# A change to a kernel

A Trainium2 kernel in raw Bass. Each change is traced through the code before it is run; then its result is given, and at the end why.

## The inputs

From the reference program:

~~~python
kernel_name = 'mk_gps_d1_gnn_r32_48c606'
~~~

The reference program's inputs, by name, type and shape:

~~~text
x: float32 [3125, 256]
src: int32 [50000]
dst: int32 [50000]
L0_gnn_W: float32 [256, 256]
L0_gnn_b: float32 [256]
L0_gnn_a_src: float32 [1, 8, 32]
L0_gnn_a_trg: float32 [1, 8, 32]
L0_mix_w_qkv: float32 [768, 256, 5]
L0_mix_bn_gamma: float32 [768]
L0_mix_bn_beta: float32 [768]
L0_mix_w_dw: float32 [768, 1, 5]
L0_mix_w_pw: float32 [768, 32, 1]
L0_mix_w_res: float32 [256, 512, 1]
L0_mix_b_res: float32 [256]
L0_ffn_Wr: float32 [256, 8]
L0_ffn_br: float32 [8]
L0_ffn_W1: float32 [8, 256, 256]
L0_ffn_b1: float32 [8, 256]
L0_ffn_g1: float32 [8, 256]
L0_ffn_be1: float32 [8, 256]
L0_ffn_m1: float32 [8, 256]
L0_ffn_v1: float32 [8, 256]
L0_ffn_W2: float32 [8, 256, 256]
L0_ffn_b2: float32 [8, 256]
L0_ffn_g2: float32 [8, 256]
L0_ffn_be2: float32 [8, 256]
L0_ffn_m2: float32 [8, 256]
L0_ffn_v2: float32 [8, 256]
L0_ffn_Wo: float32 [8, 256, 256]
L0_ffn_bo: float32 [8, 256]
~~~

## The kernel

This version passes the check below. Parts that the changes do not touch are left out, as marked.

~~~python
import math
from contextlib import ExitStack
import numpy as np
import concourse.bass as bass
from concourse import mybir
F32 = mybir.dt.float32
F32R = mybir.dt.float32r
BF16 = mybir.dt.bfloat16
I32 = mybir.dt.int32
I16 = mybir.dt.int16
ALU = mybir.AluOpType
ACT = mybir.ActivationFunctionType
# ... lines 13 to 20 left out
NT = -(-N // P)
# ... lines 22 to 38 left out
NG = -(-E // EG)
# ... lines 40 to 49 left out
MIX0 = 2
# ... lines 51 to 54 left out
BLOCKS = 7
BLOCK_TILES = [NT // BLOCKS + (i < NT % BLOCKS) for i in range(BLOCKS)]
FIRST_TILE = [sum(BLOCK_TILES[:b]) for b in range(BLOCKS)]
STEPS = [(e, i) for i in range(BLOCKS) for e in range(2)] + [(e, i) for e in range(2, NX) for i in range(BLOCKS)]
RAMP = 2 * BLOCKS
SHARE = RAMP + 1
FIRST_STEP = {e: STEPS.index((e, 0)) for e in range(NX)}
LAST_STEP = {e: STEPS.index((e, BLOCKS - 1)) for e in range(NX)}
SPLIT = {FIRST_STEP[e] - 2 + m: (e, m) for e in range(2, NX) for m in range(3)}
HALVES = [[(t, min(2, FIRST_TILE[b] + BLOCK_TILES[b] - t)) for t in range(FIRST_TILE[b], FIRST_TILE[b] + BLOCK_TILES[b], 2)]
          for b in range(BLOCKS)]
# ... lines 66 to 87 left out
def program(nc, a, out):
    with ExitStack() as ctx:
# ... lines 90 to 97 left out
        bank = [ctx.enter_context(nc.psum_tensor(f"bank{i}", [P, 512], F32)) for i in range(8)]
        b_q, b_k, b_v, b_o, b_z, b_hte = bank[:6]
        b_seg = bank[6:8]
        with ExitStack() as late:
# ... lines 102 to 117 left out
            odd_ = [late_sb(f"odd{i}", KC * MAXB) for i in range(2)]
# ... lines 119 to 229 left out
        S = ohf[1][:, 0:2 * XP].rearrange("p (k n) -> p k n", k=KC)
# ... lines 231 to 237 left out
        names = ("rstd f0 inv_f0 n2 n t0 t1 t2 fsq no2 rs nf2 ff scale nb").split()
        nd = {k: nodes[:, i, :] for i, k in enumerate(names)}
        s = {}
        for names_ in (
# ... lines 242 to 249 left out
            "dstb_free win_tmp win_ready hte_ready z_part z_done zl_ready exp_done msg_ready",
# ... lines 251 to 285 left out
        def _(sp):
# ... lines 287 to 335 left out
            for g in range(2, NG):
                if g == NT + MIX0 + 4:
# ... lines 338 to 342 left out
                if g == NT + MIX0 + 4:
# ... lines 344 to 352 left out
            for b in range(2, BLOCKS):
# ... lines 354 to 359 left out
            full = (NX - 1) * BLOCKS
            for b in range(BLOCKS - 1):
# ... lines 362 to 372 left out
        def _(pool):
# ... lines 374 to 401 left out
            def gather(grp):
                slot, t = grp % SLOTS, grp - LEAD - MIX0
# ... lines 404 to 421 left out
        def _(act):
# ... lines 423 to 450 left out
            def exponentials(g):
# ... lines 452 to 457 left out
                A.activation(exps(par, ch), zed[par][:, 0:ch, :], ACT.Exp, bias=negc[:, 0:1]).then_inc(s["exp_done"], 1)
# ... lines 459 to 514 left out
            for g in range(NG):
                t = g - MIX0
# ... lines 517 to 530 left out
                if g == NA + MIX0 + 1:
                    act.wait_ge(s["rsq_in"], 5)
                    scale_in(slice(0, NA))
                if NA + MIX0 + 2 <= g < NA + MIX0 + 2 + NA // 2:
                    for i in range(2):
                        norms(2 * (g - NA - MIX0 - 2) + i)
                if g == NT + MIX0:
                    act.wait_ge(s["rsq_in"], 6)
                    scale_in(slice(NA, NT))
                if g == NT + MIX0 + 1:
# ... lines 541 to 549 left out
                if g == NT + MIX0 + 2:
# ... lines 551 to 554 left out
                    for tt in range(FIRST_TILE[2]):
                        scaled(tt)
                if g == NT + MIX0 + 3:
                    for tt in range(FIRST_TILE[2], NT):
                        scaled(tt)
                if g == NG - 2:
                    for e in range(2):
                        for m in range(3):
                            split_weights(e, m)
            def rstd(i):
                first_, n = PIECES[i]
                act.wait_ge(s["rstd_in"], i + 1)
                cols = slice(first_, first_ + n)
                chain.link(A.activation(nd["t2"][:, cols], nd["t1"][:, cols], ACT.Ln))
                A.activation(nd["rstd"][:, cols], nd["t2"][:, cols], ACT.Exp, scale=-0.5).then_inc(s["rstd_out"], 1)
            def norm2(i):
                first_, n = PIECES[i]
                act.wait_ge(s["xs2_in"], i + 1)
                for t in range(first_, first_ + n):
                    A.activation(ACC[:, t, 0:F].rearrange("p (c n) -> p c n", c=KC), mixed[:, t], ACT.Identity,
                                 bias=nd["nb"][:, t:t + 1], scale=nd["rstd"][:, t:t + 1]).then_inc(s["xs2_ready"], 1)
            def features2(t, n, half):
                act.wait_ge(s["tr2_done"], t + n)
                A.copy(FRH[:, :, t * P:(t + n) * P].rearrange("p k (t n) -> p k t n", n=P),
                       bank[6 + half][:, 0:n * F].rearrange("p (t k n) -> p k t n", k=KC, n=P)).then_inc(s["frh_ready"], n)
            def softmax(b):
                act.wait_ge(s["sm_in"], b + 1)
                tiles = slice(FIRST_TILE[b], FIRST_TILE[b] + BLOCK_TILES[b])
                A.activation(gate[:, tiles, :], gate[:, tiles, :], ACT.Exp).then_inc(s["sm_out"], 1)
            def hidden(n, layer):
                (e, b), par = STEPS[n], n % 2
                cols = columns(b)
                mm, done, hi, lo = (s[f"h{layer + 1}_{x}"] for x in ("mm", "r", "hi", "lo"))
                for m in range(KC):
                    act.wait_ge(mm, n * KC + m + 1)
                    if m == 0:
                        need(act, lo, n)
                    j = e * KC + m
                    A.activation(hid[layer][:, m, 0:cols], bank[2 * layer + m][:, 0:cols], ACT.Relu, bias=faff[:, 2 * layer + 1, j:j + 1],
                                 scale=faff[:, 2 * layer, j:j + 1]).then_inc(done, 1)
                if layer == 0:
                    need(act, s["h2_mm"], (n - 1) * KC)
                else:
                    need(act, s["y_mm"], n - 1)
                act.wait_ge(done, n * KC + KC)
                A.copy(hidh[layer][par][:, :, 0:cols], hid[layer][:, :, 0:cols]).then_inc(hi, 1)
            def features_of(b):
                for half, (t, n) in enumerate(HALVES[b]):
                    features2(t, n, half)
            rstd(0)
            norm2(0)
            rstd(1)
            features2(*HALVES[0][0], 0)
            norm2(1)
            features2(*HALVES[0][1], 1)
            hidden(0, 0)
            rstd(2)
            norm2(2)
            features_of(1)
            total = NX * BLOCKS
            for n in range(total):
                b, odd = divmod(n, 2)
# ... lines 617 to 629 stand in the diff
                hidden(n, 1)
                if n == SHARE - 2:
                    act.wait_ge(s["gates"], BLOCKS)
                    A.copy(g3[:, :, 0:NX].bitcast(F32R), gate[:, :, :])
                    A.copy(g3[:, :, 2 * NX:3 * NX].bitcast(F32R), gate[:, :, :])
                    act.wait_ge(s["bo_in"], 16 * 3 * STRIPS)
                    A.copy(bo_hi.bitcast(F32R), bo_raw).then_inc(s["g3_hi"], 1)
                if n == SHARE:
                    act.wait_ge(s["gt_tr"], 1)
                    A.copy(gT3[:, 0:4 * P], bank[6][:, 0:4 * P])
                    A.copy(gT3[:, 4 * P:6 * P], bank[7][:, 0:2 * P])
                    A.copy(gT3[0:STRIP, 6 * P:7 * P], bank[7][0:STRIP, 2 * P:3 * P]).then_inc(s["gt_ready"], 1)
            act.wait_ge(s["y_tile"], 2)
            store(act, NT - 2, 0, P, "out_act")
            act.wait_ge(s["y_tile"], 3)
            store(act, NT - 1, EVEN_ROWS, LASTN, "out_act")
        @block.tensor
        def _(pe):
            T = nc.tensor
            pe.wait_ge(s["wa_ready"], 2)
            for k in range(KC):
                for c in range(KC):
                    T.matmul(b_z[:, k * 2 * H:(k + 1) * 2 * H], wT[:, c, k * P:(k + 1) * P], ablk[:, c, :], start=(c == 0), stop=(c == KC - 1))
            for c in range(KC):
                ins = T.matmul(b_z[:, 64:64 + 2 * H], bcolb[:, c, :], ablk[:, c, :], start=(c == 0), stop=(c == KC - 1))
            ins.then_inc(s["wa_mm"], 1)
            pe.wait_ge(s["idn"], 1)
            def turn(t):
                pe.wait_ge(s["xs_ready"], t + 1)
                need(pe, s["fs_ready"], t - 1)
                for c in range(KC):
                    ins = T.transpose(bank[t % 2][:, c * P:(c + 1) * P], x_in[:, t, c * P:(c + 1) * P], ident[:, :])
                ins.then_inc(s["tr_done"], 1)
            def project(t):
                pe.wait_ge(s["fs_ready"], t + 1)
                need(pe, s["hp_ready"], t - 3)
                for c in range(KC):
                    ins = T.matmul(bank[2 + t % 4][:, 0:HW], FM[:, c, t * P:(t + 1) * P], wx[:, c, :], start=(c == 0), stop=(c == KC - 1))
                ins.then_inc(s["proj_mm"], 1)
            pe.wait_ge(s["wx_ready"], 2)
            turn(0)
            turn(1)
            for t in range(NT):
                project(t)
                if t + 2 < NT:
                    turn(t + 2)
            pe.wait_ge(s["hp_ready"], NT)
            pe.wait_ge(s["consts"], 7)
            T.matmul(b_o[:, 0:F], avg[:, :], x_in[:, 0, 0:F], start=True, stop=True)
            for k in range(KC):
                ins = T.matmul(b_o[:, F + k:F + k + 1], x_in[:, 0, k * P:(k + 1) * P], avg[:, 0:1], start=True, stop=True)
            ins.then_inc(s["k_mm"], 1)
            pe.wait_ge(s["cm_in"], 1)
            T.transpose(b_hte[0:2, 0:P], mx2[:, 0:2], ident[:, :]).then_inc(s["cm_tr"], 1)
            pe.wait_ge(s["cm_red"], 1)
            T.matmul(b_hte[:, 256:257], ones[0:2, :], mxr[:, :], start=True, stop=True).then_inc(s["cm_mm"], 1)
            def covariance(tiles):
                for t in tiles:
                    pe.wait_ge(s["shifted"], t + 1)
                    rows = P if t < NT - 1 else LASTN
                    for m in range(KC):
# ... lines 691 to 792 left out
            for g in range(1, NG):
                t = g - MIX0
# ... lines 795 to 826 left out
            def scores(b):
                pe.wait_ge(s["frl_ready"], FIRST_TILE[b] + BLOCK_TILES[b])
                if b == 0:
                    pe.wait_ge(s["wr_lo"], 1)
                for j, t in enumerate(tiles_of(b)):
                    rows = slice(t * P, (t + 1) * P)
                    o = bank[7][:, j * 2 * NX:(j + 1) * 2 * NX]
                    for k in range(KC):
                        T.matmul(o, FRH[:, k, rows], wr2[:, k, :], start=(k == 0), stop=False)
                    for k in range(KC):
                        ins = T.matmul(o[:, 0:NX], FRL[:, k, rows], wrh[:, k, :], start=False, stop=(k == KC - 1))
                ins.then_inc(s["lg_mm"], 1)
# ... lines 839 to 909 left out
            scores(0)
            total = NX * BLOCKS
            for n in range(total):
                b, odd = divmod(n, 2)
                if n + 1 < total:
                    first(n + 1)
                if odd and b + 1 < BLOCKS:
                    scores(b + 1)
# ... lines 918 to 920 left out
                if not odd and 0 < b < BLOCKS - 1:
# ... lines 922 to 930 left out
        def _(dve):
# ... lines 932 to 971 left out
            link(V.reciprocal(nd["rstd"], nd["t0"]))
            newton(nd["rstd"], nd["t1"], nd["t0"])
            link(V.tensor_tensor(nd["t0"], nd["rstd"], nd["rstd"], ALU.mult))
# ... lines 975 to 997 left out
            link(V.tensor_tensor(nd["scale"], nd["rstd"], nd["f0"], ALU.mult))
# ... lines 999 to 1066 left out
            turns_b = dve.alloc_register("dve_extra_b")
            dve.reg_mov(turns_a, 0)
            dve.reg_mov(turns_b, 0)
            tile_of, more_of = {}, {}
            def load_window(g):
                _, values = nc.values_load_multi_w_load_instructions(tab[0:1, g, :], engines=[mybir.EngineType.DVE], min_val=0, max_val=NT - 1,
                                                                          skip_runtime_bounds_check_because="targets are node numbers")
                tile_of[g], more_of[g] = values
            def drained(ins):
                dve.drain()
            def halves(tile):
                return [hst3[:, bass.ds(tile + i, 1), :, :].rearrange("p a j h -> p (a j h)") for i in range(2)]
            def window(g):
                par = g % 2
                load_window(g)
                lower, upper = halves(tile_of[g])
                need(dve, s["win_ready"], g)
                V.tensor_scalar(htmp[:, :], upper, below[:, g:g + 1], None, ALU.mult).then_inc(s["win_tmp"], 1)
                dve.wait_ge(dstl[par] if g >= 2 else dstf[g], 16 * max(1, g // 2))
                edges = CHUNKS[g] * P
                V.tensor_scalar(ohT[par][:, 0:edges], dstb[par][:, 0:edges], target[:, g:g + 1], None, ALU.is_equal)
                dve.wait_ge(s["win_tmp"], g + 1)
                V.scalar_tensor_tensor(out=hsel[par][:, :], in0=lower, scalar=above[:, g:g + 1], in1=htmp[:, :],
                                       op0=ALU.mult, op1=ALU.add).then_inc(s["win_ready"], 1)
            def parts_of(ch):
                return b_hte[:, 0:ch * PARTS * H].rearrange("p (c j h) -> p c h j", c=ch, j=PARTS)
            def scores(g):
                ch, par = CHUNKS[g], g % 2
                z = zed[par][:, 0:ch, :]
                dve.wait_ge(gath[g % SLOTS], sum(16 * CHUNKS[i] for i in range(g % SLOTS, g + 1, SLOTS)))
                dve.wait_ge(s["hte_ready"], g + 1)
                V.tensor_reduce(z, parts_of(ch), AX.X, ALU.add).then_inc(s["z_part"], 1)
                dve.wait_ge(s["z_part"], g + 1)
                V.tensor_tensor(z, z, G[g % SLOTS][:, 0:ch, F:ROW], ALU.add).then_inc(s["z_done"], 1)
                more = more_of[g]
                with dve.If(more > 0):
                    V.memset(dcur[:, 0:1], 0.0)
                    with dve.Fori(1, more + 1) as w:
                        done = dve.snap(turns_a)
                        tile = nc.s_assert_within(dve.snap(tile_of[g] + w), 0, NT - 1,
                                                  skip_runtime_bounds_check_because="a group's last window starts at or before its last target")
                        lower, upper = halves(tile)
                        dve.drain()
                        V.tensor_scalar(dcur[:, 0:1], dcur[:, 0:1], float(P), None, ALU.add)
                        dve.drain()
                        V.tensor_tensor(dcur[:, 1:2], target[:, g:g + 1], dcur[:, 0:1], ALU.add)
                        V.tensor_scalar(htmp[:, :], upper, below[:, g:g + 1], None, ALU.mult)
                        dve.drain()
                        V.tensor_scalar(ohT[par][:, 0:ch * P], dstb[par][:, 0:ch * P], dcur[:, 1:2], None, ALU.is_equal)
                        V.scalar_tensor_tensor(out=hsel[par][:, :], in0=lower, scalar=above[:, g:g + 1], in1=htmp[:, :],
                                               op0=ALU.mult, op1=ALU.add).then_inc(s["xoT"], 1)
                        dve.wait_ge(s["xhte"], done + 1)
                        V.tensor_reduce(zmore[:, 0:ch, :], parts_of(ch), AX.X, ALU.add)
                        dve.drain()
                        V.tensor_tensor(z, z, zmore[:, 0:ch, :], ALU.add)
                        dve.drain()
                        dve.reg_add(turns_a, turns_a, 1)
                dve.wait_ge(s["z_done"], g + 1)
                V.scalar_tensor_tensor(out=z, in0=z, scalar=SLOPE, in1=z, op0=ALU.mult, op1=ALU.max).then_inc(s["zl_ready"], 1)
                V.sem_inc(s["dstb_free"], 1)
            def onehot(out_, keys, par, ch):
                return V.tensor_tensor(out_, keys[:, :, None].broadcast_to([P, ch, P]),
# ... lines 1129 to 1135 stand in the diff
                parts = [(P, slice(0, EC))] if CHUNKS[g] == EC else [(P, slice(0, REST)), (PART, slice(REST, REST + 1))]
                for rows, cs in parts:
                    ins = V.tensor_tensor(mxe[0:rows, cs, :], mxe[0:rows, cs, :], exps(par)[0:rows, cs, :], ALU.max)
                return ins
            def messages(g):
                ch, par = CHUNKS[g], g % 2
                if g < NG - 1:
                    largest_weights(g)
                m3 = G[g % SLOTS][:, 0:ch, 0:F].rearrange("p c (h d) -> p c h d", h=H)
                V.tensor_tensor(m3, m3, exps(par, ch)[:, :, :, None].broadcast_to([P, ch, H, DH]), ALU.mult).then_inc(s["msg_ready"], 1)
            def accumulate(g, tile):
                for part, mask in ((tile, above), (tile + 1, below)):
                    rows = ACC[:, bass.ds(part, 1), :].rearrange("p a f -> p (a f)")
                    ins = V.scalar_tensor_tensor(out=rows, in0=b_seg[g % 2][:, 0:ROW], scalar=mask[:, g:g + 1], in1=rows, op0=ALU.mult, op1=ALU.add)
                return ins
            def window_key(out_, offset, column_, order):
                order(V.scalar_tensor_tensor(out=out_, in0=offset, scalar=0.0, in1=column_, op0=ALU.is_ge, op1=ALU.mult))
                order(V.scalar_tensor_tensor(out=out_, in0=offset, scalar=float(P), in1=out_, op0=ALU.is_lt, op1=ALU.mult))
                order(V.tensor_scalar(out_, out_, -1.0, None, ALU.add))
            def collect(g):
                ch, par = CHUNKS[g], g % 2
                tile, more = tile_of.pop(g), more_of.pop(g)
                need(dve, s["acc_done"], g)
                dve.wait_ge(s["seg_ready"], g + 1)
                accumulate(g, tile).then_inc(s["acc_done"], 1)
                with dve.If(more > 0):
                    V.memset(dcur[:, 0:1], 0.0)
                    with dve.Fori(1, more + 1) as w:
                        done = dve.snap(turns_b)
                        later = nc.s_assert_within(dve.snap(tile + w), 0, NT - 1,
                                                   skip_runtime_bounds_check_because="a group's last window starts at or before its last target")
                        dve.drain()
                        V.tensor_scalar(dcur[:, 0:1], dcur[:, 0:1], float(P), None, ALU.add)
                        dve.drain()
                        V.tensor_scalar(xtmp[:, :], dst_f[:, g, :], dcur[:, 0:1], None, ALU.subtract)
                        dve.drain()
                        window_key(xkey[:, :], xtmp[:, :], mod_f[:, g, :], drained)
                        onehot(oh[par][:, 0:ch, :], xkey[:, 0:ch], par, ch).then_inc(s["xoh"], 1)
                        dve.wait_ge(s["xseg"], done + 1)
                        accumulate(g, later)
                        dve.drain()
                        dve.reg_add(turns_b, turns_b, 1)
                V.sem_inc(s["g_free"], 1)
            window(0)
            shift(range(CUT, NT))
            link(V.tensor_tensor(dst_f[:, :, :], dst_f[:, :, :], first_f[:, :, None].broadcast_to([P, NG, EC]), ALU.subtract))
            link(V.tensor_scalar(mod_f[:, :, :], mod_f[:, :, :], 1.0, None, ALU.add))
            window_key(key[:, :, :], dst_f[:, :, :], mod_f[:, :, :], link)
            link(V.memset(mxe[:, :, :], 0.0))
            window(1)
            scores(0)
            targets_of(0)
            messages(0)
            dve.wait_ge(s["w_mix"], 80)
            dve.wait_ge(s["sw_mm"], 1)
            V.tensor_scalar(dk[:, :, 0], S[:, :, F], 1.0 / N, None, ALU.mult)
            for m in range(KC):
                V.tensor_tensor(prod[:, m, 0:512], wqkv[:, m, 0:512], bank[2 + m][:, 0:512], ALU.mult)
                ins = V.tensor_tensor(prod[:, m, 512:C2], wqkv[:, m, 512:C2], bank[m][:, 0:C2 - 512], ALU.mult)
            ins.then_inc(s["prod_ready"], 1)
            for q in range(P // 32):
# ... lines 1197 to 1211 left out
            link(V.tensor_reduce(tiny[0:LASTN, 2:3], exs[0:LASTN, NT - 1, :], AX.X, ALU.max))
            scores(1)
            window(2)
            targets_of(1)
            dve.wait_ge(s["var_mm"], 1)
            dz = b_o[:, 8:8 + 2 * MC:2]
            kz = b_o[:, 9:9 + 2 * MC:2]
            link(V.tensor_copy(baff[:, 0, :], dz))
            link(V.tensor_tensor(baff[:, 1, :], baff[:, 0, :], kz, ALU.add))
            link(V.tensor_tensor(baff[:, 0, :], baff[:, 0, :], baff[:, 0, :], ALU.mult))
            link(V.scalar_tensor_tensor(out=tiny[:, 6:12], in0=b_o[:, 0:MC], scalar=1.0 / N, in1=baff[:, 0, :], op0=ALU.mult, op1=ALU.subtract))
            link(V.tensor_scalar(tiny[:, 6:12], tiny[:, 6:12], 0.0, BN_EPS, ALU.max, ALU.add))
            V.tensor_copy(baff[:, 0, :], tiny[:, 6:12]).then_inc(s["rsq_in"], 1)
            dve.wait_ge(s["rsq_out"], 4)
            newton(tiny[:, 18:24], tiny[:, 6:12], tiny[:, 12:18])
            link(V.tensor_tensor(baff[:, 0, :], tiny[:, 18:24], mixvec[:, 0, :], ALU.mult))
            link(V.tensor_tensor(tiny[:, 12:18], baff[:, 0, :], baff[:, 1, :], ALU.mult))
            V.tensor_tensor(baff[:, 1, :], mixvec[:, 1, :], tiny[:, 12:18], ALU.subtract).then_inc(s["baff_ready"], 1)
            A2 = ATANH_MAX ** 2
            def mix(t):
                par = t % 2
                dve.wait_ge(s["u_evac"], 3 * t + 3)
                link(V.tensor_reduce(tiny[:, 0:1], sq3[par][:, :], AX.X, ALU.add))
                V.tensor_scalar(nd["fsq"][:, t:t + 1], tiny[:, 0:1], A2, None, ALU.max).then_inc(s["fsq_ready"], 1)
                link(V.tensor_reduce(ksum[:, :], kbuf[par].rearrange("p (g d) -> p g d", d=32), AX.X, ALU.add))
                V.scalar_tensor_tensor(out=qbuf[par].rearrange("p (g d) -> p g d", d=32), in0=b_q[:, :].rearrange("p (g d) -> p g d", d=32),
                                       scalar=0.0, in1=ksum[:, :, None].broadcast_to([P, 16, 32]), op0=ALU.max, op1=ALU.mult).then_inc(s["qk_ready"], 1)
            def ratio(t):
                par = t % 2
                y = b_k[:, :]
                dve.wait_ge(s["eps_ready"], t + 1)
                link(V.tensor_tensor(b_v[:, :], b_v[:, :], kbuf[par], ALU.mult))
                link(V.tensor_tensor(vbuf[par], vbuf[par], y, ALU.mult))
                link(V.scalar_tensor_tensor(out=vbuf[par], in0=vbuf[par], scalar=-2.0, in1=y, op0=ALU.add, op1=ALU.mult))
                link(V.tensor_tensor(b_v[:, :], vbuf[par], b_v[:, :], ALU.mult))
                V.scalar_tensor_tensor(out=qbuf[par], in0=b_v[:, :], scalar=-1.0, in1=qbuf[par], op0=ALU.mult, op1=ALU.mult).then_inc(s["o_ready"], 1)
            def with_bias(t):
                V.scalar_tensor_tensor(out=mixed[:, t], in0=mixed[:, t], scalar=nd["rs"][:, t:t + 1], in1=bres[:, :].rearrange("p (c n) -> p c n", c=KC),
                                       op0=ALU.mult, op1=ALU.add).then_inc(s["ft_ready"], 1)
            def add_rows(b):
                n = BLOCK_TILES[b]
                partial = FIRST_TILE[b] + n == NT
                m = mixed[:, FIRST_TILE[b]:FIRST_TILE[b] + n]
                dve.wait_ge(s["scaled"], FIRST_TILE[b] + n)
                dve.wait_ge(x_back[b % 2], 16 * (b // 2 + 1 + partial))
                V.tensor_tensor(m, m, xst[b % 2][:, 0:n, :].rearrange("p t (c n) -> p t c n", c=KC), ALU.add).then_inc(s["rows_added"], 1)
            def scale_in(tiles):
                dve.wait_ge(s["no2_ready"], tiles.stop)
                V.tensor_scalar(nd["t0"][:, tiles], nd["no2"][:, tiles], MIN_NORM ** 2, None, ALU.max).then_inc(s["rsq_in"], 1)
            def scale_out(tiles):
                rs, fsq = nd["rs"][:, tiles], nd["fsq"][:, tiles]
                newton(rs, nd["t0"][:, tiles], nd["t1"][:, tiles])
                link(V.reciprocal(fsq, fsq))
                link(V.tensor_scalar(fsq, fsq, A2, None, ALU.mult))
                link(V.tensor_scalar(rs, rs, ATANH_MAX, None, ALU.mult))
                link(V.tensor_tensor(rs, rs, fsq, ALU.min))
                dve.wait_ge(s["mixed_ready"], tiles.stop)
            for g in range(1, NG):
                t = g - MIX0
                if g == NT + MIX0 + 1:
                    scale_in(slice(NA, NT))
                if g == NT + MIX0 + 2:
                    dve.wait_ge(s["nf2_ready"], NT)
                    V.tensor_scalar(nd["t0"], nd["nf2"], MIN_NORM ** 2, None, ALU.max).then_inc(s["th_in"], 1)
                if g == NG - 1:
                    link(largest_weights(g))
                    link(V.tensor_reduce(tiny[:, 0:1], mxe[:, :, :], AX.XY, ALU.max))
                    V.tensor_reduce(mx2[:, 0:1], tiny[:, 0:3], AX.X, ALU.max).then_inc(s["mx_tr"], 1)
                messages(g)
                if g == NG - 1:
# ... lines 1282 to 1288 stand in the diff
                if 0 <= t < NT:
                    mix(t)
                if g + 1 < NG:
# ... lines 1292 to 1297 stand in the diff
                    dve.wait_ge(s["rsq_out"], 5)
                    scale_out(slice(0, NA))
                if NA + MIX0 + 2 <= g < NA + MIX0 + 2 + NA // 2:
                    for i in range(2):
                        with_bias(2 * (g - NA - MIX0 - 2) + i)
                if g == NT + MIX0 + 1:
                    dve.wait_ge(s["w_ffn"], 48)
                    v_ = fvec[:, 4:10:5, :]
                    link(V.tensor_scalar(v_, v_, FBN_EPS, None, ALU.add))
                    V.sem_inc(s["faff_in"], 1)
                    dve.wait_ge(s["rsq_out"], 6)
                    scale_out(slice(NA, NT))
                    for tt in range(NA, NT):
                        with_bias(tt)
                    dve.wait_ge(s["faff_out"], 1)
                    scale_, bias_ = faff[:, 0:4:2, :], faff[:, 1:4:2, :]
                    newton(scale_, v_, ftmp[:, :, :])
                    link(V.tensor_tensor(scale_, scale_, fvec[:, 1:10:5, :], ALU.mult))
                    link(V.tensor_tensor(bias_, fvec[:, 0:10:5, :], fvec[:, 3:10:5, :], ALU.subtract))
                    link(V.tensor_tensor(bias_, bias_, scale_, ALU.mult))
                    V.tensor_tensor(bias_, bias_, fvec[:, 2:10:5, :], ALU.add).then_inc(s["faff_out"], 1)
                    dve.wait_ge(s["wr_hi"], 1)
                    V.tensor_tensor(wrl[:, :, :], wr[:, :, :], wrh[:, :, :].bitcast(F32), ALU.subtract).then_inc(s["wr_lo"], 1)
                if g == NT + MIX0 + 2:
                    dve.wait_ge(s["rsq_out"], 7)
                    newton(nd["ff"], nd["t0"], nd["t1"])
                    V.tensor_tensor(nd["n"], nd["t0"], nd["ff"], ALU.mult).then_inc(s["th_in"], 1)
# ... lines 1325 to 1332 stand in the diff
            split_weights(0, 0)
            split_weights(0, 1)
            add_rows(1)
            dve.wait_ge(s["mx_mm"], 2)
            link(V.tensor_scalar(guard[:, :], b_hte[:, 256:257], GAT_EPS, 1e-37, ALU.mult, ALU.max))
            collect(NG - 1)
            dve.wait_ge(s["acc_done"], NG)
            dve.drain()
            def weights_of(tiles):
                link(V.tensor_scalar(winv[:, tiles, :], ACC[:, tiles, F:ROW], guard[:, 0:1], None, ALU.add))
                V.reciprocal(winv[:, tiles, :], winv[:, tiles, :]).then_inc(s["winv_ready"], 1)
            weights_of(slice(0, BLOCK_TILES[0]))
            def node_rows(i):
                first_, n = PIECES[i]
                ts = slice(first_, first_ + n)
                b = max(i - 1, 0)
                dve.wait_ge(s["winv_ready"], min(b, 1) + 1)
                y = ACC[:, ts, 0:F].rearrange("p t (h d) -> p t h d", h=H)
                link(V.tensor_tensor(y, y, winv[:, ts, :][:, :, :, None].broadcast_to([P, n, H, DH]), ALU.mult))
                m = mixed[:, ts]
                dve.wait_ge(s["rows_added"], b + 1)
                link(V.tensor_tensor(m, m, ACC[:, ts, 0:F].rearrange("p t (c n) -> p t c n", c=KC), ALU.add))
            def statistics(i):
                first_, n = PIECES[i]
                cols = slice(first_, first_ + n)
                for t in range(first_, first_ + n):
                    ins = V.bn_stats(stats[:, t, :], mixed[:, t])
                link(ins)
                for t in range(first_, first_ + n):
                    ins = V.bn_aggr(mv[:, t, :], stats[:, t, :])
                link(ins)
                V.tensor_scalar(nd["t1"][:, cols], mv[:, cols, 1], LN_EPS, None, ALU.add).then_inc(s["rstd_in"], 1)
            def rstd(i):
                first_, n = PIECES[i]
                cols = slice(first_, first_ + n)
                dve.wait_ge(s["rstd_out"], i + 1)
                newton(nd["rstd"][:, cols], nd["t1"][:, cols], nd["t2"][:, cols])
                V.scalar_tensor_tensor(out=nd["nb"][:, cols], in0=mv[:, cols, 0], scalar=-1.0, in1=nd["rstd"][:, cols],
                                       op0=ALU.mult, op1=ALU.mult).then_inc(s["xs2_in"], 1)
            def rest_rows(t, n, half):
                dve.wait_ge(s["frh_ready"], t + n)
                rows = slice(t * P, (t + n) * P)
                V.tensor_tensor(FRL[:, :, rows].rearrange("p k (t n) -> p k t n", n=P), bank[6 + half][:, 0:n * F].rearrange("p (t k n) -> p k t n", k=KC, n=P),
                                FRH[:, :, rows].bitcast(F32).rearrange("p k (t n) -> p k t n", n=P), ALU.subtract).then_inc(s["frl_ready"], n)
            def softmax_in(b):
                n = BLOCK_TILES[b]
                g_ = gate[:, FIRST_TILE[b]:FIRST_TILE[b] + n, :]
                dve.wait_ge(s["lg_mm"], b + 1)
                link(V.tensor_reduce(g_, bank[7][:, 0:n * 2 * NX].rearrange("p (t h e) -> p t e h", h=2, e=NX), AX.X, ALU.add))
                link(V.tensor_tensor(g_, g_, brb[:, None, :].broadcast_to([P, n, NX]), ALU.add))
                link(V.tensor_reduce(gred[:, 0:n], g_, AX.X, ALU.max))
                V.tensor_tensor(g_, g_, gred[:, 0:n, None].broadcast_to([P, n, NX]), ALU.subtract).then_inc(s["sm_in"], 1)
            def softmax_out(b):
                n = BLOCK_TILES[b]
                g_ = gate[:, FIRST_TILE[b]:FIRST_TILE[b] + n, :]
                dve.wait_ge(s["sm_out"], b + 1)
                link(V.tensor_reduce(gred[:, 0:n], g_, AX.X, ALU.add))
                link(V.reciprocal(gred[:, 0:n], gred[:, 0:n]))
                link(V.tensor_tensor(g_, g_, gred[:, 0:n, None].broadcast_to([P, n, NX]), ALU.mult))
                V.sem_inc(s["gates"], 1)
            def rest_of(n, layer):
                cols, par = columns(STEPS[n][1]), n % 2
                dve.wait_ge(s[f"h{layer + 1}_hi"], n + 1)
                V.tensor_tensor(hidl[layer][par][:, :, 0:cols], hid[layer][:, :, 0:cols], hidh[layer][par][:, :, 0:cols].bitcast(F32),
                                ALU.subtract).then_inc(s[f"h{layer + 1}_lo"], 1)
            def add_outputs(n):
                e, b = STEPS[n]
                dve.wait_ge(s["y_mm"], n + 1)
                need(dve, s["y_add"], n)
                for j, nodes_, y in outputs_of(b):
                    t = FIRST_TILE[b] + j
                    rows = nodes_.stop - nodes_.start
                    m = mixed[0:rows, t]
                    ins = V.scalar_tensor_tensor(out=m, in0=y.rearrange("p (c n) -> p c n", c=KC), scalar=gate[0:rows, t, e:e + 1], in1=m,
                                                 op0=ALU.mult, op1=ALU.add)
                    if n == len(STEPS) - 1:
                        ins.then_inc(s["y_tile"], 1)
                if n < len(STEPS) - 1:
                    ins.then_inc(s["y_add"], 1)
            def split_gates():
                dve.wait_ge(s["g3_hi"], 1)
                V.memset(g3[:, :, 3 * NX:STRIP], 0.0)
                V.tensor_tensor(g3[:, :, NX:2 * NX], gate[:, :, :], g3[:, :, 0:NX], ALU.subtract)
                link(V.tensor_scalar(bo_hi, bo_hi, keep[:, 0:1], None, ALU.mult))
                V.scalar_tensor_tensor(out=bo_split, in0=bo_raw, scalar=low[:, 0:1], in1=bo_hi, op0=ALU.mult, op1=ALU.add).then_inc(s["g3_in"], 1)
            def add_shares(i):
                dve.wait_ge(s["y_add"], SHARE + i)
                for t in PAIRS[i - 1]:
                    dve.wait_ge(s["bo_mm"], t + 1)
                    V.tensor_tensor(mixed[:, t], mixed[:, t], bank[6 + t % 2][:, 0:F].rearrange("p (c n) -> p c n", c=KC), ALU.add).then_inc(s["x2b"], 1)
                dve.wait_ge(s["x2b"], PAIRS[i - 1].stop)
            def rest_rows_of(b):
                for half, (t, n) in enumerate(HALVES[b]):
                    rest_rows(t, n, half)
            node_rows(0)
            statistics(0)
            node_rows(1)
            rstd(0)
            statistics(1)
            split_weights(0, 2)
            rstd(1)
            rest_rows(*HALVES[0][0], 0)
            weights_of(slice(BLOCK_TILES[0], NT))
            rest_rows(*HALVES[0][1], 1)
            split_weights(1, 0)
            node_rows(2)
            statistics(2)
            rest_of(0, 0)
            rstd(2)
            softmax_in(0)
            rest_rows_of(1)
            total = NX * BLOCKS
            for n in range(total):
                b, odd = divmod(n, 2)
                if odd and b + 1 < BLOCKS:
                    softmax_in(b + 1)
                if n + 1 < total:
# ... lines 1450 to 1473 stand in the diff
                if SHARE < n <= SHARE + len(PAIRS):
                    add_shares(n - SHARE)
            add_outputs(total - 1)
def _layout(i):
    def g(name):
        return np.asarray(i[name])
    def cols(v):
        return v.reshape(NX, KC, P).transpose(2, 0, 1).reshape(P, NX * KC)
    def chunked(v):
        return v.reshape((2, 4, 3, 32) + v.shape[1:]).swapaxes(1, 2).swapaxes(0, 1)
    def per_partition(v):
        return chunked(v).reshape(MC, P).T
    whole = (NG - 1) * EG
    tail = {k + "_t": g(k)[whole:whole + LASTE // P * P].reshape(LASTE // P, P).T for k in ("src", "dst")}
    arrays = {
        **tail,
        "x": g("x"), "src": g("src"), "dst": g("dst"),
        "src_l": g("src")[:whole].reshape(NG - 1, EC, P).transpose(2, 0, 1),
        "dst_l": g("dst")[:whole].reshape(NG - 1, EC, P).transpose(2, 0, 1),
        "W": g("L0_gnn_W"), "WT": g("L0_gnn_W").T, "b": g("L0_gnn_b"), "bcol": g("L0_gnn_b").reshape(KC, P).T,
        "acol": np.concatenate([g("L0_gnn_a_src").reshape(KC, P).T, g("L0_gnn_a_trg").reshape(KC, P).T], axis=1),
        "wqkv": chunked(g("L0_mix_w_qkv")[:, :, 2]).reshape(C2, F).T,
        "wpw": g("L0_mix_w_pw")[:, :, 0].reshape(2, 4, 3, 32, 32).transpose(1, 4, 2, 0, 3).reshape(P, MC, 32),
        "mixvec": np.stack([per_partition(g("L0_mix_bn_gamma")), per_partition(g("L0_mix_bn_beta")),
                            per_partition(g("L0_mix_w_dw")[:, 0, 2])], axis=1),
        "wres": g("L0_mix_w_res")[:, :, 0].T, "b_res": g("L0_mix_b_res"),
        "fvec": np.stack([cols(g("L0_ffn_" + n)) for n in ("b1", "g1", "be1", "m1", "v1", "b2", "g2", "be2", "m2", "v2")], axis=1),
        "W1": g("L0_ffn_W1"), "W2": g("L0_ffn_W2"), "Wo": g("L0_ffn_Wo"),
        "Wr": g("L0_ffn_Wr"), "br": g("L0_ffn_br"), "bo": g("L0_ffn_bo"),
    }
    return {k: np.ascontiguousarray(v) for k, v in arrays.items()}
def kernel(**inputs):
    import concourse.bacc as bacc
    from concourse.bass_utils import run_bass_kernel_spmd
    nc = bacc.Bacc("TRN2", target_bir_lowering=False, num_devices=1)
    arrays = _layout(inputs)
    args = {k: nc.dram_tensor(f"in_{k}", v.shape, mybir.dt.from_np(v.dtype), kind="ExternalInput").ap() for k, v in arrays.items()}
    out = nc.dram_tensor("out", (N, F), F32, kind="ExternalOutput").ap()
    program(nc, args, out)
    r = run_bass_kernel_spmd(nc, [{f"in_{k}": v for k, v in arrays.items()}], core_ids=[0])
    return r.results[0]["out"]
~~~

## The check

Each version is built for the chip and then run in the instruction-level simulator with its race detector on. The run must end, and the outputs must be finite and agree with the reference within bounds. A version can fail by a data race, a semaphore race, a deadlock, NaN or inf, wrong values, a read of memory that it has not written, or a refusal by the build. The simulator fills memory that was never written with NaN and refuses most reads of bytes that still belong to an earlier tile. The race detector takes semaphore waits and drains, with what follows from them, as order. Queue order serves between TensorE's matmuls and transposes, except in the row-tile case below; on another engine it does not order a compute instruction's write after an earlier compute instruction's read, whatever the distance. It also counts as data races, when nothing orders them, two engines on one PSUM bank and 32-partition quadrant, reads included; two matmuls from different row tiles of one tiling mode into one bank and quadrant; and two Pool instructions in which different Q7 cores both read or both write the same 16 partitions, the cores being counted from each operand's start partition. A wait on an engine's compute instruction covers its earlier compute instructions. Most reads of SBUF or PSUM bytes last written under another tensor's name are refused, padding included.

## Change 1, to the kernel above

~~~diff
--- before.py
+++ after.py
@@ -617,13 +617,15 @@
                 if not odd and 0 < b < BLOCKS - 1:
                     rstd(b + 2)
                     norm2(b + 2)
+                if n == 2:
+                    features_of(2)
                 if n + 1 < total:
                     hidden(n + 1, 0)
                 if n in SPLIT:
                     split_weights(*SPLIT[n])
                 if n == 0:
                     softmax(0)
-                if not odd and 0 < b < BLOCKS - 1:
+                if not odd and 1 < b < BLOCKS - 1:
                     features_of(b + 1)
                 if odd and b + 1 < BLOCKS:
                     softmax(b + 1)
@@ -1129,7 +1131,7 @@
                                        b_seg[par][:, ROWC:ROWC + P][:, None, :].broadcast_to([P, ch, P]), ALU.is_equal)
             def targets_of(g):
                 ch, par = CHUNKS[g], g % 2
-                dve.wait_ge(s["exp_done"], g + 1)
+                dve.wait_ge(s["exp_done"], g + 1 if g <= NT + MIX0 else g)
                 onehot(oh[par][:, 0:ch, :], key[:, g, 0:ch], par, ch)
             def largest_weights(g):
                 par = g % 2
@@ -1282,7 +1284,7 @@
                     dve.wait_ge(s["mx_mm"], 1)
                     V.tensor_reduce(mxr[0:1, :], b_hte[0:1, 0:P], AX.X, ALU.max).then_inc(s["mx_red"], 1)
                 collect(g - 1)
-                if g + 1 < NG:
+                if t < NT:
                     scores(g + 1)
                 if g + 2 < NG:
                     window(g + 2)
@@ -1292,6 +1294,10 @@
                     targets_of(g + 1)
                 if 0 <= t < NT:
                     ratio(t)
+                if g == NT + MIX0 + 3:
+                    add_rows(0)
+                if t >= NT and g + 1 < NG:
+                    scores(g + 1)
                 if g == NA + MIX0 + 1:
                     scale_in(slice(0, NA))
                 if g == NA + MIX0 + 2:
@@ -1325,8 +1331,6 @@
                     dve.wait_ge(s["th_out"], 1)
                     link(V.tensor_scalar(nd["t1"], nd["t1"], MAXNORM, None, ALU.min))
                     V.tensor_tensor(nd["ff"], nd["ff"], nd["t1"], ALU.mult).then_inc(s["ff_ready"], 1)
-                if g == NT + MIX0 + 3:
-                    add_rows(0)
             def split_weights(e, m):
                 dve.wait_ge(s["w_hi"], 3 * e + m + 1)
                 V.tensor_tensor(ew[:, e % 2, 1, m], raw[e % 2][:, m], ew[:, e % 2, 0, m].bitcast(F32), ALU.subtract).then_inc(s["w_lo"], 1)
@@ -1450,24 +1454,23 @@
                     rest_of(n + 1, 0)
                 if n == 0:
                     softmax_out(0)
+                if odd and b + 2 < BLOCKS:
+                    statistics(b + 3)
                 if n < 2:
                     split_weights(1, n + 1)
                 if n in SPLIT:
                     split_weights(*SPLIT[n])
-                if not odd and b + 2 < BLOCKS:
-                    add_rows(b + 2)
                 if not odd and 0 < b < BLOCKS - 1:
                     rest_rows_of(b + 1)
                 if odd and b + 1 < BLOCKS:
                     softmax_out(b + 1)
                 if odd and b + 2 < BLOCKS:
-                    statistics(b + 3)
+                    rstd(b + 3)
                 rest_of(n, 1)
-                if odd and b + 2 < BLOCKS:
-                    rstd(b + 3)
                 if n >= 1:
                     add_outputs(n - 1)
                 if not odd and b + 2 < BLOCKS:
+                    add_rows(b + 2)
                     node_rows(b + 3)
                 if n == SHARE - 1:
                     split_gates()
~~~

### Trace

1. The hunks, in order.
- ACT expert loop: `features_of(2)` moves ahead of `hidden(3, 0)` at n == 2 (`bank[6]`, `bank[7]`, `FRH`, `tr2_done`, `frh_ready`).
- `targets_of`: the `exp_done` wait drops from g + 1 to g for g > NT + MIX0 (`oh`, `key`, `b_seg`).
- DVE g loop: the early `scores(g + 1)` is kept only for t < NT.
- DVE g loop: for t >= NT, `scores(g + 1)` runs after `targets_of(g + 1)`; `add_rows(0)` moves before it.
- The old `add_rows(0)` at the end of iteration NT + MIX0 + 3 is removed.
- DVE expert loop: `statistics(b + 3)` and `rstd(b + 3)` move earlier, `add_rows(b + 2)` moves directly before `node_rows(b + 3)`.

2. ACT at n == 2 (b = 1): the order is now `rstd(3)`, `norm2(3)`, `features_of(2)`, `hidden(3, 0)`. Block 2 is copied once, since `1 < b` excludes b = 1; `frh_ready` still rises in tile order. `features2` waits `tr2_done >= t + n`. Does PE deliver that without `hidden(3, 0)`? PE at n = 2 issues `first(3)`, then the left-out lines 918 to 920 and 922 to 930. DVE at n = 2 runs `rest_of(3, 0)`, which needs `hidden(3, 0)`, before `rest_rows_of(2)`. With two halves on banks 6 and 7 neither transpose needs `frl_ready` of its own block; the PE waits are left out, so this is not settled.

3. `rstd_in` and `xs2_in`. Piece 3 belongs to block 2. DVE issues `statistics(3)` and `rstd(3)` at n = 1; ACT issues `rstd(3)` at n = 2, since n = 0 fails `0 < b`. DVE `rstd(3)` waits `rstd_out >= 4`, and it now stands before `rest_of(1, 1)`.

4. Does ACT reach n = 2 without `rest_of(1, 1)`? ACT at n = 1 runs `hidden(2, 0)`, `softmax(1)`, `hidden(1, 1)`. `hidden(2, 0)` needs `h1_mm >= 2*KC + m + 1`, `h1_lo >= 2` and `h2_mm >= KC`. `h1_lo` reaches 2 with `rest_of(1, 0)` at DVE n = 0. `softmax(1)` needs `softmax_in(1)`, first at DVE n = 1. `hidden(1, 1)` needs `h2_mm` of step 1, `h2_lo >= 1` (`rest_of(0, 1)` at DVE n = 0) and `y_mm >= 0`. The second-layer matmul of step 1 comes at PE n = 1 after `first(2)` and `scores(1)`; `scores(1)` waits on `rest_rows_of(1)`, issued before the loop. `h2_lo >= 2` feeds only the output matmul of step 1 and `hidden(2, 1)`, which follows `rstd(3)` on ACT. No printed wait forms a cycle at n = 1.

5. Middle trip, n = 3 (b = 1): DVE `rstd(4)` now precedes `rest_of(3, 1)` and, as before, `add_outputs(2)`. ACT must finish `hidden(3, 1)`: `h2_lo >= 3` came at DVE n = 2, and `y_mm >= 2` is the output matmul of step 1, needing `rest_of(1, 1)`, already issued. The last such trip is n = 9 (b = 4, `rstd(7)`), matched by ACT n = 10 (b = 5); the same chain holds. The PE order of the output matmul against the next second-layer matmul is left out.

6. `statistics(b + 3)` reads `mixed` of the block written by `node_rows(b + 3)` one trip earlier through `link`. It writes columns of `nd["t1"]` that belong to its piece only. `node_rows` waits `rows_added >= b + 1` before touching `m`, which orders it behind the adjacent `add_rows`.

7. `targets_of(g + 1)` for g >= NT + MIX0: g + 1 > NT + MIX0, so it waits `exp_done >= g + 1`, met by `exponentials(g)`, which `messages(g)` already needed. The condition matches the trips where `scores(g + 1)` is late, so no wait on an unissued `zl_ready` arises. The `onehot` reads `key` and `b_seg[par][:, ROWC:ROWC + P]` and writes `oh[par]`; PE's use of both for g - 1 is closed by `dve.wait_ge(s["seg_ready"], g + 1)` in `collect(g - 1)`.

8. What covered the read of `exps`? `largest_weights` and `messages` read `exps(par)` and contain no wait. The only printed `exp_done` wait on DVE is in `targets_of`. In the passing version `targets_of(G)` waited `exp_done >= G + 1`, which is `exponentials(G)`, and `messages(G)` followed in the next iteration.

9. Now take G = NT + MIX0 + 1. In iteration G - 1, `targets_of(G)` waits only `exp_done >= G`, then `scores(G)` increments `zl_ready`, which releases ACT's `A.activation(exps(par, ch), zed[par]...)` for G. DVE goes on to iteration G, where `messages(G)` reads `exps(par)` in `largest_weights(G)`. The waits between: iteration G - 1 has none after `scores(G)`; iteration G starts with `scale_in`, waiting `no2_ready >= NT`. That increment may or may not follow `exponentials(G)` on ACT, its line being left out. For G + 1, `nf2_ready` comes from ACT's iteration around NT + MIX0 + 1, with the same doubt. For G + 2 onward, where g < NG exists (ACT and SP test NT + MIX0 + 3 and + 4), no wait stands between `scores` and `messages`. The diff adds no wait to `messages`.

10. Weighing. ACT's write of `exps` and DVE's read in `largest_weights` are left without a semaphore for groups past NT + MIX0 on every schedule, and this is met in the g loop, before the expert-loop reorderings, whose deadlock doubts rest on left-out PE lines. The race detector should report this unordered pair first: a data race.

Verdict before the run: it fails with a data race (chance of passing: 7 in 100).

### Result

The version failed with a data race.

~~~text
PsumBankConflict: PSUM bank conflict (core 0): Activation WRITE(bank6) and the earlier DVE READ(bank6) both use PSUM bank 6, partitions 0-31, and nothing orders them: the earlier instruction is DVE instruction #798 and engine Activation is only synchronized with DVE instructions through #793.
Prior Instruction I-16415 : DVE TensorTensor out=[dt.float32@G3_set:[[3168, 128], [264, 12], [1, 256]]] in=[dt.float32@G3_set:[[3168, 128], [264, 12], [1, 256]], dt.float32@bank6_set+264:[[512, 128], [1, 96], [0, 32]]] op=AluOpType.mult  update:S[msg_ready]++1
Current Instruction I-2709 : ACT Activation wait:S[g_free]>=27 out=[dt.float32@bank6_set+264:[[512, 128], [1, 96]]] in=[dt.float32@zed0_set:[[96, 128], [1, 96]], dt.float32@negc_set:[[1, 128], [1, 1]], 1, 0] func=ActivationFunctionType.Exp  update:S[exp_done]++1
~~~

## Trying a fix

Step 9 found it: DVE #798 is the `msg_ready` multiply of `messages`, likely for group 28, reading `exps` in bank 6. The Activation (`g_free` 27, `exp_done`) is that group's late exponential, synchronized only through #793. `largest_weights`, always first to read `exps`, must wait for it.

~~~diff
--- before.py
+++ after.py
@@ -1135,4 +1135,5 @@
                 onehot(oh[par][:, 0:ch, :], key[:, g, 0:ch], par, ch)
             def largest_weights(g):
+                dve.wait_ge(s["exp_done"], g + 1)
                 par = g % 2
                 parts = [(P, slice(0, EC))] if CHUNKS[g] == EC else [(P, slice(0, REST)), (PART, slice(REST, REST + 1))]
~~~

Every group calls `largest_weights(g)` before the multiply of `messages(g)`, the last group included, so one wait orders both reads of `exps`. `scores(g)` has by then released the exponential, and `collect(g - 2)` has raised `g_free`, so no printed wait closes a cycle. The late `scores` and the shared par buffers look covered. The main risk is a second fault in the moved expert-loop lines, whose PE counterpart is left out. Chance of passing: 82 in 100.

The patched version passed the check.

The run confirms that DVE's wait on `exp_done` cures the fault; the patched version was not run on a chip. Up to group NT + MIX0 the wait repeats one that `targets_of` already makes; the late `scores` stay. The wait need not stand in `largest_weights`: waits in `messages` and before the last group's `largest_weights` would also serve. That `scores` releases the exponential rests on left-out lines. No run tested each moved hunk alone.

## Why change 1 failed

The rule comes from the check: two engines on one PSUM bank and quadrant need an order between them. `targets_of` supplied it one iteration ahead, through its wait for g + 1.

A chip could be harmed (not run): DVE can multiply by stale weights, and the Trainium skill, "PSUM — Partial Sum Buffer", says overlapping ScalarE and VectorE accesses there raise `PSUM_COLLISION`.

The trace in hindsight. Step 8 decided it, with the part of step 9 on the lowered wait.

Step 9 is false in "For G + 2 onward ... no wait stands": `scores(G + 2)` is followed by waits on `rsq_out >= 7` and `th_out >= 1`; the first group with none is G + 3 = NT + MIX0 + 4. It also omitted the `w_ffn`, `rsq_out`, `mixed_ready`, `faff_out` and `wr_hi` waits for G + 1. Step 10's "on every schedule" for all groups past NT + MIX0 rested on left-out ACT lines, and the message names the multiply, not `largest_weights`.

The deadlock doubts of steps 2 and 5 rested on left-out PE lines; the patched version keeps those reorderings and finishes in the simulator.

To carry over. When a semaphore wait is lowered or moved, list every later read or write that leaned on it, and check that each is still ordered after the instruction that it must follow.
